# A change to a kernel

A Trainium2 kernel in raw Bass. Each change is traced through the code before it is run; then its result is given, and at the end why.

## The inputs

From the reference program:

~~~python
kernel_name = 'mk_perceiver_d1_seqx_r2_f9c0ec'
~~~

The reference program's inputs, by name, type and shape:

~~~text
x: float32 [2, 128, 512]
ctx_1024: float32 [2, 2048, 512]
mask_BxS2_bf0: bool [2, 2048]
L0_xattn_wq: float32 [512, 512]
L0_xattn_bq: float32 [512]
L0_xattn_wk: float32 [512, 512]
L0_xattn_bk: float32 [512]
L0_xattn_wv: float32 [512, 512]
L0_xattn_bv: float32 [512]
L0_xattn_wo: float32 [512, 512]
L0_xattn_bo: float32 [512]
L0_attn_Wq: float32 [512, 512]
L0_attn_bq: float32 [512]
L0_attn_Wk: float32 [512, 512]
L0_attn_bk: float32 [512]
L0_attn_Wv: float32 [512, 512]
L0_attn_bv: float32 [512]
L0_attn_Wo: float32 [512, 512]
L0_attn_bo: float32 [512]
L0_ffn_gate_w: float32 [8, 512]
L0_ffn_w1: float32 [8, 512, 512]
L0_ffn_b1: float32 [8, 512]
L0_ffn_w2: float32 [8, 512, 512]
L0_ffn_b2: float32 [8, 512]
L0_ffn_w3: float32 [8, 512, 512]
L0_ffn_b3: float32 [8, 512]
L0_ffn_sw1: float32 [512, 512]
L0_ffn_sb1: float32 [512]
L0_ffn_sw2: float32 [512, 512]
L0_ffn_sb2: float32 [512]
L0_ffn_sw3: float32 [512, 512]
L0_ffn_sb3: float32 [512]
~~~

## The kernel

This version passes the check below. Parts that the changes do not touch are left out, as marked.

~~~python
from contextlib import ExitStack
import concourse.bass as bass
from concourse import mybir
F32 = mybir.dt.float32
F32R = mybir.dt.float32r
U8 = mybir.dt.uint8
ALU = mybir.AluOpType
ACT = mybir.ActivationFunctionType
AX = mybir.AxisListType
P = 128
BANK = 512
B, T, D = 2, 128, 512
TOK = B * T
S2 = 2048
H, HD = 16, 32
IC = D // P
HPC = P // HD
SC = float(HD) ** -0.5
# ... lines 19 to 24 left out
CK = 256
# ... lines 26 to 37 left out
LOAD_C_AT = {8: 3, 14: 4, 20: 5}
TB = 3
PTS = 2 * HPC
PB = 8
KROWS = 3 * HD + 1
WARM = 11
WARM_ROWS = (5, 3)
# ... lines 45 to 50 stand in the diff
    q_dram = nc.dram_tensor("q_parts", [2, P, IC, TOK], F32, kind="Internal").ap()
    mask_dram = nc.dram_tensor("mask_row", [B, S2], F32, kind="Internal").ap()
    ctx = ExitStack()
    with ctx:
        def sb(name, shape, dt=F32, scope=ctx):
            return scope.enter_context(nc.sbuf_tensor(name, shape, dt))
        def sem(name):
            return ctx.enter_context(nc.semaphore(name))
        def f32(ap):
            return ap.bitcast(F32)
        ident = sb("ident", [P, P])
        bias_x = sb("bias_x", [P, 3, IC])
        bias_a = sb("bias_a", [P, 3, IC])
        aT = sb("aT", [P, IC, TOK])
# ... lines 65 to 76 left out
        wo_x = sb("wo_x", [P, IC, D])
        swq = sb("swq", [P, IC, D])
        x1 = sb("x1", [P, B, D])
        rb_x = sb("rb_x", [P, D])
        rb_a = sb("rb_a", [P, D])
# ... lines 82 to 87 left out
        v = sb("v", [P, KT, HS, HD], F32, att)
# ... lines 89 to 99 left out
        fac_rep = prob[:, 0, 0:2 * UNITS * HD].rearrange("p (a i l d) -> p a i l d", a=PAIRS, i=2, l=2)
        x_a = prob[:, 0, 0:B * D].rearrange("p (b d) -> p b d", b=B)
        xn_a = prob[:, 0, B * D:2 * B * D].rearrange("p (b d) -> p b d", b=B)
        xnT_a = prob[:, 1, 0:IC * TOK].rearrange("p (c t) -> p c t", c=IC)
        q_hi = prob[:, 1, IC * TOK:2 * IC * TOK].rearrange("p (c t) -> p c t", c=IC)
        wq_a = prob[:, 2, 0:IC * D].rearrange("p (c d) -> p c d", c=IC)
        q_raw = prob[:, 3, 0:IC * TOK].rearrange("p (c t) -> p c t", c=IC)
        q_lo = prob[:, 3, IC * TOK:2 * IC * TOK].rearrange("p (c t) -> p c t", c=IC)
# ... lines 108 to 111 left out
        late = ExitStack()
        self_w = ExitStack()
        swk = sb("swk", [P, IC, D], F32, self_w)
        swv = sb("swv", [P, IC, D], F32, self_w)
        swo = sb("swo", [P, IC, D], F32, self_w)
        self_w.close()
        e_hi1 = sb("e_hi1", [P, 3, IC, D], F32R, late)
# ... lines 119 to 125 stand in the diff
        xn = sb("xn", [P, B, D], F32, late)
        xnT = sb("xnT", [P, IC, TOK], F32, late)
        eraw = sb("eraw", [P, 3, IC, D], F32, late)
        e_hi0 = sb("e_hi0", [P, 3, IC, D], F32R, late)
        e_lo0 = sb("e_lo0", [P, 3, IC, D], F32R, late)
        x3_hi = sb("x3_hi", [P, IC, TOK], F32R, late)
        x3_lo = sb("x3_lo", [P, IC, TOK], F32R, late)
        sc16 = sb("sc16", [P, B, 2 * E], F32, late)
        rep16 = sb("rep16", [P, B, 2 * E], F32, late)
# ... lines 135 to 141 stand in the diff
        v_s = sb("v_s", [P, B, D], F32, self_)
        a2T = sb("a2T", [P, IC, TOK], F32, self_)
        sc_s = sb("sc_s", [P, B * HPC, IC, T], F32, self_)
        pt_s = sb("pt_s", [P, PTS, IC, T], F32, self_)
        snmx = sb("snmx", [P, B * HPC, IC], F32, self_)
        ssum = sb("ssum", [P, B * HPC, IC], F32, self_)
        srd = sb("srd", [P, B * HPC, IC], F32, self_)
        self_.close()
        e_lo1 = sb("e_lo1", [P, 3, IC, D], F32R, late)
        silu = sb("silu", [P, 2, TOK], F32, late)
        gf = sb("gf", [P, 2, TOK], F32, late)
        g_hi = sb("g_hi", [P, 2, FC, TOK], F32R, late)
        g_lo = sb("g_lo", [P, 2, FC, TOK], F32R, late)
        late.close()
        S = ctx.enter_context(nc.psum_tensor("S", [P, 4, BANK], F32))
        TP = ctx.enter_context(nc.psum_tensor("TP", [P, TB, BANK], F32))
        O = ctx.enter_context(nc.psum_tensor("O", [P, BANK], F32))
        mask_in, x_in, wq_in, bias_in = sem("mask_in"), sem("x_in"), sem("wq_in"), sem("bias_in")
        consts = sem("consts")
        ones_made = sem("ones_made")
        mask_made, mask_stored = sem("mask_made"), sem("mask_stored")
        ln_stat, ln_mv, ln_std, ln_rstd, ln_done = (sem(n) for n in ("ln_stat", "ln_mv", "ln_std", "ln_rstd", "ln_done"))
        xT_mm, xT_out = sem("xT_mm"), sem("xT_out")
        q_mm, q_made, q_hi_out, q_lo_out, q_stored = sem("q_mm"), sem("q_made"), sem("q_hi_out"), sem("q_lo_out"), sem("q_stored")
        wraw_in = [sem("wraw_in_k"), sem("wraw_in_v")]
        craw_in = [sem(f"craw_in_{n}") for n in range(CS)]
        w_hi_made, w_hi_pool, w_made = sem("w_hi_made"), sem("w_hi_pool"), sem("w_made")
        c_hi_made, c_hi_pool = sem("c_hi_made"), sem("c_hi_pool")
        c_made = [sem(f"c_made_{c}") for c in range(NCH)]
        k_mm, k_hi_out, k_out = sem("k_mm"), sem("k_hi_out"), sem("k_out")
        k_stacked = [[sem(f"k_stacked_{g}_{n}") for n in range(2)] for g in range(HPC)]
        v_mm, v_out = sem("v_mm"), sem("v_out")
        q_stacked = [sem(f"q_stacked_{o}") for o in range(OC)]
        mask_stacked = sem("mask_stacked")
        first_c, first_w, first_rest = sem("first_c"), sem("first_w"), sem("first_rest")
        s_mm, nmx_made, exp_done = sem("s_mm"), sem("nmx_made"), sem("exp_done")
        t_mm, pv_mm, o_out = sem("t_mm"), sem("pv_mm"), sem("o_out")
        pt_out = [sem("pt_out_act"), sem("pt_out_dve")]
        fac_step, fac_exp, fac_made, rb_mm = sem("fac_step"), sem("fac_exp"), sem("fac_made"), sem("rb_mm")
        o_normed, o_summed, fold_made, fold_mm, a_done = (
            sem(n) for n in ("o_normed", "o_summed", "fold_made", "fold_mm", "a_done"))
        late_w = [sem(f"late_w{i}") for i in range(5)]
        x1_in, row_in, rb_v_in, ffn_small_in = sem("x1_in"), sem("row_in"), sem("rb_v_in"), sem("ffn_small_in")
        bo_added, oproj_mm, x1_done = sem("bo_added"), sem("oproj_mm"), sem("x1_done")
        sq_mm, sk_mm, sv_mm = sem("sq_mm"), sem("sk_mm"), sem("sv_mm")
        sq_out, sk_out, sv_out, causal_made = sem("sq_out"), sem("sk_out"), sem("sv_out"), sem("causal_made")
        ss_mm, ss_max, ss_exp, ss_rd, ss_normed, sT_mm, sT_out = (
            sem(n) for n in ("ss_mm", "ss_max", "ss_exp", "ss_rd", "ss_normed", "sT_mm", "sT_out"))
        so_mm, so_out, bo2_added, oproj2_mm, x2_done = (sem(n) for n in ("so_mm", "so_out", "bo2_added", "oproj2_mm", "x2_done"))
# ... lines 191 to 196 stand in the diff
            sem(n) for n in ("h_mm", "silu_made", "g_made", "g_hi_made", "g_split", "y_mm"))
        out_stored = sem("out_stored")
        KST = 3 * 16
        QST = 3 * 16
        QSTORED = 2 * 16
        def order(s):
            ends = [("rb", s), ("normalise", s), ("oproj", 0), ("fold", s)]
# ... lines 204 to 209 left out
            out += [("K", 3), ("V", 2), ("K", 4), ("V", 3), ("S", 0), ("E", 0), ("K", 5), ("S", 1), ("E", 1),
                    ("V", 4), ("S", 2), ("E", 2), ("K", 6), ("S", 3), ("E", 3), ("K", 7), ("S", 4), ("E", 4), ("W", 0),
                    ("V", 5), ("C", 0), ("S", 5), ("E", 5), ("V", 6), ("C", 1), ("A", 0), ("A", 1), ("S", 6),
                    ("A", 2), ("A", 3), ("V", 7), ("W", 1), ("C", 2), ("E", 6), ("S", 7)]
            for g in range(BSTEPS, STAGE_STEPS):
                out += [("A", g)]
                for what, at in (("S", SCORES_AT), ("E", EXP_AT)):
# ... lines 217 to 220 left out
                if g % BSTEPS == BSTEPS - 1:
                    out += [("O", n) for n in range(g - 2 * BSTEPS + 1, g - BSTEPS + 1)]
            out += [("O", g) for g in range(STAGE_STEPS - BSTEPS, STAGE_STEPS)]
# ... lines 224 to 237 left out
        def all_experts(eng, expert):
            expert(0, 0, True, False)
            expert(1, 1, False, False)
            with eng.Fori(1, NE // 2) as k:
                expert(2 * k, 0, False, False)
                expert(2 * k + 1, 1, False, False)
            expert(NE - 1, 0, False, True)
        def e_hi(slot):
            return (e_hi0, e_hi1)[slot]
        def e_lo(slot):
            return (e_lo0, e_lo1)[slot]
        def wait_chunk(eng, s, c):
            eng.wait_ge(c_made[c], s + 1)
        def load_queries(eng, s):
            b, half = s // 2, s % 2
            for o in range(OC):
                for n, part in enumerate((0, 0, 1)):
                    eng.dma_start(f32(qst[n * HD:(n + 1) * HD, o, :, :]),
                                  q_dram[part, :, half * OC + o, b * T:(b + 1) * T].rearrange(
                                      "(g r) t -> r g t", g=HPC)).then_inc(q_stacked[o], 16)
        def load_mask(eng, b):
            eng.dma_start(f32(kst[3 * HD:KROWS, :, :, :]).rearrange("p o g k -> p (o g) k"),
                          mask_dram[b:b + 1, :].unsqueeze(1).to_broadcast([1, HS, S2])).then_inc(mask_stacked, 16)
        def v_bank(n):
            return O[:, :] if n % 2 else TP[:, 2, :]
        def oproj_bank(b):
            return 3 if b == 0 else 1
# ... lines 265 to 270 stand in the diff
        @block.sync
        def _(sp):
            def first():
                sp.dma_start(mask_u, mask).then_inc(mask_in, 16)
                sp.dma_start(craw[:, 0], ctxT[0, 0]).then_inc(craw_in[0], 16)
                sp.dma_start(x_a, x.rearrange("b t d -> t b d")).then_inc(x_in, 16)
                sp.dma_start(craw[:, 1], ctxT[0, 1]).then_inc(craw_in[1], 16)
                sp.dma_start(bias_x[:, :, :], xbias).then_inc(bias_in, 16)
                sp.dma_start(bias_a[:, :, :], abias).then_inc(bias_in, 16)
                sp.dma_start(wq_a, xwT[0]).then_inc(wq_in, 16)
                sp.dma_start(craw[:, 2], ctxT[0, 2]).then_inc(craw_in[2], 16)
                sp.wait_ge(mask_made, 5)
                sp.dma_start(mask_dram, f32(mask_r)).then_inc(mask_stored, 16)
                sp.wait_ge(mask_stored, 16)
                load_mask(sp, 0)
            def stack_keys(s, n):
                sp.wait_ge(k_hi_out, s * NCH + n + 1)
                for g in range(HPC):
                    rows = slice(g * HD, (g + 1) * HD)
                    for at, part in ((0, 0), (2 * HD, 0), (HD, 1)):
                        if g == 0 and part == 1:
                            sp.wait_ge(k_out, s * NCH + n + 1)
                        sp.dma_start(f32(kst[at:at + HD, :, g, (n - 1) * CK:(n + 1) * CK]),
                                     k_parts[n // 2 % 2][rows, part]).then_inc(k_stacked[g][n // 2 % 2], 16)
            def store_queries():
                sp.wait_ge(q_lo_out, 2)
                for n, part in enumerate((q_hi, q_lo)):
                    sp.dma_start(q_dram[n], part).then_inc(q_stored, 16)
            def stage(s):
                if s > 0:
                    sp.wait_ge(s_mm, UNITS * s)
                    load_queries(sp, s)
                    if s % 2 == 0:
                        load_mask(sp, s // 2)
# ... lines 305 to 312 left out
            sp.wait_ge(v_mm, STAGES * NCH)
            sp.dma_start(wo_x[:, :, :], xwT[3]).then_inc(late_w[0], 16)
            sp.dma_start(x1[:, :, :], x.rearrange("b t d -> t b d")).then_inc(x1_in, 16)
            sp.dma_start(rb_x[:, :], rowbias[0].partition_broadcast(P)).then_inc(row_in, 16)
            sp.dma_start(rb_a[:, :], rowbias[1].partition_broadcast(P)).then_inc(row_in, 16)
            sp.dma_start(swq[:, :, :], awT[0]).then_inc(late_w[1], 16)
            for n, (w, src) in enumerate(((swk, awT[1]), (swv, awT[2]), (swo, awT[3]))):
                sp.dma_start(w[:, :, :], src).then_inc(late_w[2 + n], 16)
# ... lines 321 to 327 stand in the diff
                    if not first_one:
                        sp.wait_ge(e_made, 3 * e + k - 2)
                    sp.dma_start(eraw[:, k], w[e] if isinstance(e, int) else w[bass.ds(e, 1)].rearrange(
# ... lines 331 to 339 stand in the diff
                n = slot(s, c)
                nc.gpsimd.tensor_tensor(c_lo[:, n], craw[:, n], f32(c_hi[:, n]), ALU.subtract).then_inc(c_made[c], 1)
            def split_c(s, c):
                n = slot(s, c)
                pool.wait_ge(craw_in[n], 16 * ((s * NCH + c) // CS + 1))
                pool.wait_ge(v_mm, s * NCH + c - CS + 1)
# ... lines 346 to 348 left out
            def split_w(s, n):
# ... lines 350 to 356 left out
                nc.gpsimd.tensor_tensor(w_lo[:, n], wraw[:, n], f32(w_hi[:, n]), ALU.subtract).then_inc(w_made, 1)
            def mask_row():
                pool.wait_ge(mask_made, 1)
                nc.gpsimd.tensor_scalar(mask_nan[:, 0:1], mask_nan[:, 0:1], -3.0e38, 10.0, ALU.mult, ALU.mult).then_inc(mask_made, 1)
                pool.wait_ge(mask_made, 2)
                nc.gpsimd.tensor_tensor(mask_nan[:, 1:2], mask_nan[:, 0:1], mask_nan[:, 0:1], ALU.subtract).then_inc(mask_made, 1)
                pool.wait_ge(mask_made, 3)
                nc.gpsimd.tensor_scalar(mask_r, mask_u, NEG, mask_nan[:, 1:2], ALU.mult, ALU.add).then_inc(mask_made, 2)
# ... lines 365 to 375 left out
            def factors(s, n):
                if n == 1:
                    pool.wait_ge(fac_step, 5 * s + 1)
                    nc.gpsimd.tensor_tensor(fac[:, :, :, :], nmin[:, :, :].unsqueeze(2).to_broadcast([P, OC, 2, HPC]),
                                            nmx[:, :, :, :], ALU.subtract).then_inc(fac_step, 1)
                elif n == 2:
                    pool.wait_ge(fac_exp, s + 1)
                    nc.gpsimd.tensor_tensor(den[:, :, :, :], den[:, :, :, :], fac[:, :, :, :], ALU.mult).then_inc(fac_step, 1)
                elif n == 3:
                    pool.wait_ge(fac_step, 5 * s + 3)
                    nc.gpsimd.tensor_tensor(dsum[:, :, :], den[:, :, 0, :], den[:, :, 1, :], ALU.add).then_inc(fac_step, 1)
                elif n >= 5:
# ... lines 388 to 390 left out
                    nc.gpsimd.tensor_tensor(
                        fac_rep[:, 2 * o:2 * o + 2, i, :, :],
                        fac[:, o, i, :].rearrange("p (a l) -> p a l", l=2).unsqueeze(3).to_broadcast([P, 2, 2, 2 * HD]),
                        nmin[:, o, :].rearrange("p (a l) -> p a l", l=2).unsqueeze(3).to_broadcast([P, 2, 2, 2 * HD]),
                        ALU.mult).then_inc(fac_made, 1)
            def constants():
                nc.gpsimd.memset(ident[:, :], 0.0).then_inc(consts, 1)
                nc.gpsimd.memset(epsc[:, :], EPS).then_inc(consts, 1)
                pool.wait_ge(consts, 2)
                nc.gpsimd.affine_select(out=ident[:, :], in_=ident[:, :], compare_op=ALU.not_equal, fill=1.0,
                                        base=0, pattern=[[-1, P]], channel_multiplier=1).then_inc(consts, 1)
            def folding():
# ... lines 403 to 405 left out
                for q in range(HPC):
                    rows = slice(q * HD, (q + 1) * HD)
                    for n in range(2):
                        at = n * 2 * HD + q // 2 * HD
                        nc.gpsimd.tensor_copy(fold[rows, n, at:at + HD], ident[rows, rows]).then_inc(fold_made, 1)
                pool.wait_ge(fold_made, 1 + 2 * HPC)
            constants()
            folding()
            mask_row()
            for c in range(1, CS):
                pool.wait_ge(c_hi_made, act_splits(0, c))
                rest_c(0, c)
# ... lines 418 to 423 stand in the diff
                                    base=0, pattern=[[-1, T]], channel_multiplier=1).then_inc(consts, 1)
            pool.wait_ge(row_in, 32)
            pool.wait_ge(ln_done, 2 * B)
            nc.gpsimd.tensor_tensor(x1[:, :, :], x1[:, :, :], rb_a[:, :].unsqueeze(1).to_broadcast([P, B, D]),
                                    ALU.add).then_inc(bo2_added, 1)
            for n in range(B * HPC):
# ... lines 430 to 435 stand in the diff
                for ic in range(IC):
                    ready(ic)
                    (ah, al), (bh, bl) = a(ic), b(ic)
                    for n, (l, r) in enumerate(((ah, bh), (ah, bl), (al, bh))):
                        mm = nc.tensor.matmul(out_ap, l, r, start=(ic == 0 and n == 0),
                                              stop=(ic == IC - 1 and n == 2))
                return mm
            def plain(out_ap, a, b):
                for ic in range(IC):
                    mm = nc.tensor.matmul(out_ap, a(ic), b(ic), start=(ic == 0), stop=(ic == IC - 1))
                return mm
            def transpose_x(n, b, src):
                pe.wait_ge(ln_done, B * n + b + 1)
                for ic in range(IC):
                    mm = nc.tensor.transpose(TP[:, b, ic * P:(ic + 1) * P], src[:, b, ic * P:(ic + 1) * P],
                                             ident[:, :])
                mm.then_inc(xT_mm, 1)
            def oproj(b):
# ... lines 454 to 458 left out
                plain(S[:, oproj_bank(b), :], lambda ic: aT[:, ic, b * T:(b + 1) * T], lambda ic: wo_x[:, ic, :]).then_inc(oproj_mm, 1)
            def transpose_queries():
                pe.wait_ge(consts, 3)
                for b in range(B):
                    pe.wait_ge(ln_done, b + 1)
                    for ic in range(IC):
                        mm = nc.tensor.transpose(S[:, b, ic * P:(ic + 1) * P], xn_a[:, b, ic * P:(ic + 1) * P],
                                                 ident[:, :])
                    mm.then_inc(xT_mm, 1)
            def project_q(n):
                if n == 0:
                    pe.wait_ge(wq_in, 16)
                    pe.wait_ge(xT_out, B)
                for o in range(2):
                    oc = 2 * n + o
                    mm = plain(S[:, 2 + n, o * TOK:(o + 1) * TOK],
                               lambda ic: wq_a[:, ic, oc * P:(oc + 1) * P], lambda ic: xnT_a[:, ic, :])
                mm.then_inc(q_mm, 1)
            def project_k(s, c):
# ... lines 478 to 483 left out
                first_one = s == 0 and c == 0
                if c == 0 and not first_one:
                    pe.wait_ge(w_made, 2 * s + 1)
                if not first_one:
# ... lines 488 to 490 left out
                for o in range(OC):
                    cols = slice(o * P, (o + 1) * P)
                    mm = products(TP[:, c % 2, o * CK:(o + 1) * CK],
                                  lambda ic: (w_hi[:, 0, ic, cols], w_lo[:, 0, ic, cols]),
                                  lambda ic: (c_hi[:, slot(s, c), ic, :], c_lo[:, slot(s, c), ic, :]),
                                  *([quarter_ready] if first_one and o == 0 else []))
                mm.then_inc(k_mm, 1)
            def project_v(s, c):
                bank = v_bank(c)
# ... lines 500 to 511 left out
            def scores(s, u):
                h, half = unit(u)
                if u == 0:
                    pe.wait_ge(q_stacked[0], QST * (s + 1))
                    pe.wait_ge(mask_stacked, 16 * (s // 2 + 1))
                    if s == 0:
                        pe.wait_ge(ones_made, 1)
                        pe.wait_ge(xT_out, B)
# ... lines 520 to 611 left out
            def self_q(b):
                pe.wait_ge(late_w[1], 16)
                pe.wait_ge(xT_out, B + b + 1)
# ... lines 615 to 626 left out
            def self_v(b):
# ... lines 628 to 630 left out
                plain(self_bank("v", b), lambda ic: xnT[:, ic, b * T:(b + 1) * T], lambda ic: swv[:, ic, :]).then_inc(sv_mm, 1)
# ... lines 632 to 650 left out
            def self_transposes(n):
# ... lines 652 to 658 left out
                for oc in range(IC):
                    mm = nc.tensor.transpose(TP[:, n % 2, oc * T:(oc + 1) * T], sc_s[:, n, oc, :], ident[:, :])
                mm.then_inc(sT_mm, 1)
            def self_times_v(b):
# ... lines 663 to 667 left out
                for oc in range(IC):
                    for g in range(HPC):
                        h = HPC * oc + g
                        mm = nc.tensor.matmul(self_bank("o", b)[g * HD:(g + 1) * HD, oc * T:(oc + 1) * T],
                                              v_s[:, b, h * HD:(h + 1) * HD], pt_s[:, HPC * b + g, oc, :],
                                              start=True, stop=True)
                mm.then_inc(so_mm, 1)
            def residual():
                pe.wait_ge(bo2_added, 1)
                pe.wait_ge(ss_exp, HPC + 2)
                nc.tensor.matmul(S[:, 1, :], ident[:, :], x1[:, 1, :], start=True, stop=False)
            def multiply_meanwhile(n):
                pe.wait_ge(ss_exp, B * HPC)
                for _n in range(n):
                    nc.tensor.matmul(S[:, 3, 0:P], ident[:, :], ident[:, :], start=True, stop=True)
            def self_oproj(b, half):
                if half == 0:
                    pe.wait_ge(late_w[4], 16)
                    pe.wait_ge(so_out, b + 1)
                    pe.wait_ge(ss_exp, HPC + b + 1)
                for ic in range(2 * half, 2 * half + 2):
                    mm = nc.tensor.matmul(S[:, b, :], a2T[:, ic, b * T:(b + 1) * T], swo[:, ic, :],
# ... lines 690 to 711 left out
            self_transposes(7)
            self_oproj(0, 1)
            self_times_v(1)
            residual()
            self_oproj(1, 0)
            self_oproj(1, 1)
            transpose_x(2, 0, xn)
# ... lines 719 to 739 stand in the diff
                    bank = up_bank(0)[:, n * TOK:(n + 1) * TOK]
                    if n == 0:
                        pe.wait_ge(x3_hi_made, B)
                    for ic in range(IC):
                        nc.tensor.matmul(bank, e_hi(slot)[:, n, ic, 0:P], x3_hi[:, ic, :], start=(ic == 0), stop=False)
                        nc.tensor.matmul(bank, e_lo(slot)[:, n, ic, 0:P], x3_hi[:, ic, :], start=False, stop=False)
                    if n == 0:
                        pe.wait_ge(x3_made, B)
                    for ic in range(IC):
                        mm = nc.tensor.matmul(bank, e_hi(slot)[:, n, ic, 0:P], x3_lo[:, ic, :], start=False, stop=(ic == IC - 1))
                return mm
            def up(e, slot, f):
                if f == 0:
                    pe.wait_ge(e_made, 3 * e + 2)
                if not isinstance(e, int) or e > 0:
                    pe.wait_ge(g_made, FC * (e - 1) + f + 1)
# ... lines 756 to 762 stand in the diff
                    return
                for n in range(2):
                    cols = slice(f * P, (f + 1) * P)
                    mm = products(up_bank(f)[:, n * TOK:(n + 1) * TOK],
                                  lambda ic: (e_hi(slot)[:, n, ic, cols], e_lo(slot)[:, n, ic, cols]),
                                  lambda ic: (x3_hi[:, ic, :], x3_lo[:, ic, :]))
                mm.then_inc(h_mm, 1)
            def down(e, slot):
                if isinstance(e, int) and e == 0:
                    pe.wait_ge(x2_done, B)
                pe.wait_ge(e_made, 3 * e + 3)
                pe.wait_ge(acc_step, B * e)
# ... lines 775 to 785 stand in the diff
                        second_biases()
                    if f == 2 and not first_one:
# ... lines 788 to 795 stand in the diff
            all_experts(pe, expert)
        @block.scalar
        def _(act):
            def load_w(s):
                for n in range(2):
                    if s > 0:
                        act.wait_ge(w_made, 2 * s)
# ... lines 803 to 831 left out
            def outputs_out(s, n):
# ... lines 833 to 835 left out
                nc.scalar.copy(oraw[:, n, :, :].rearrange("p a t -> p (a t)"), O[:, :]).then_inc(o_out, 1)
            def probabilities_out(s, g):
# ... lines 838 to 843 left out
                nc.scalar.copy(pt_of(g), TP[:, g % TB, :]).then_inc(pt_out[0], 1)
            def exps(s, u):
# ... lines 846 to 855 left out
                one = (slice(None), h // HPC, half, slice(h % HPC, h % HPC + 1))
                nc.scalar.activation(home(h), S[:, 2 * (u % 2):2 * (u % 2) + 2, :].rearrange("p n k -> p (n k)"),
                                     ACT.Exp, bias=nmx[one], accum_out=den[one]).then_inc(exp_done, 1)
            def stage(s):
                last = s == STAGES - 1
                for what, n in order(s):
# ... lines 862 to 880 left out
                    elif what == "O" and n % GSTEPS == GSTEPS - 1:
                        outputs_out(s, n // GSTEPS)
                    elif what == "F" and n == 1:
                        act.wait_ge(fac_step, 5 * s + 2)
                        nc.scalar.activation(fac[:, :, :, :], fac[:, :, :, :], ACT.Exp).then_inc(fac_exp, 1)
# ... lines 886 to 897 left out
            def split_e(e, slot, k):
                act.wait_ge(eraw_in[k], 16 * e + 16)
                if not isinstance(e, int) or e >= 2:
                    if k < 2:
                        act.wait_ge(h_mm, FC * (e - 1))
                    else:
                        act.wait_ge(y_mm, B * (e - 1))
                nc.scalar.copy(e_hi(slot)[:, k], eraw[:, k]).then_inc(e_hi_made, 1)
            def transposed_out(b):
                act.wait_ge(xT_mm, B + b + 1)
                nc.scalar.copy(xnT[:, :, b * T:(b + 1) * T],
                               TP[:, b, :].rearrange("p (c t) -> p c t", c=IC)).then_inc(xT_out, 1)
# ... lines 910 to 915 left out
            def self_exps(n):
                act.wait_ge(ss_max, n + 1)
                for oc in range(IC):
                    i = nc.scalar.activation(sc_s[:, n, oc, :], S[:, n % HPC, oc * T:(oc + 1) * T], ACT.Exp,
# ... lines 920 to 924 left out
            nc.scalar.copy(ident_r[:, :], ident[:, :]).then_inc(causal_made, 1)
# ... lines 926 to 928 left out
            nc.scalar.activation(spare[:, 1:2], epsc[:, 0:1], ACT.Exp)
# ... lines 930 to 939 left out
            for b in range(B):
                ln_sqrt(2, b)
                act.wait_ge(xT_mm, 2 * B + b + 1)
                nc.scalar.copy(x3_hi[:, :, b * T:(b + 1) * T], TP[:, b, :].rearrange("p (c t) -> p c t", c=IC)).then_inc(x3_hi_made, 1)
            act.wait_ge(oproj2_mm, B)
            for k in range(2):
# ... lines 946 to 959 stand in the diff
                    if f == 0 and (not isinstance(e, int) or e >= 2):
                        act.wait_ge(y_mm, B * (e - 1))
                    nc.scalar.copy(g_hi[:, slot, f, :], gf[:, f % 2, :]).then_inc(g_hi_made, 1)
            all_experts(act, expert)
        @block.vector
        def _(dve):
# ... lines 966 to 972 left out
            def layer_norm_rows(n, b, src, dst):
# ... lines 974 to 976 left out
                nc.vector.tensor_scalar(dst[:, b, :], src[:, b, :], mv[:, b, 0:1], rstd[:, b:b + 1],
                                        ALU.subtract, ALU.mult).then_inc(ln_done, 1)
            def transposed_out(n, b, dst):
                dve.wait_ge(xT_mm, B * n + b + 1)
                nc.vector.tensor_copy(dst[:, :, b * T:(b + 1) * T],
                                      TP[:, b, :].rearrange("p (c t) -> p c t", c=IC)).then_inc(xT_out, 1)
            def split_w():
                dve.wait_ge(w_hi_made, 1)
                nc.vector.tensor_tensor(w_lo[:, 1], wraw[:, 1], f32(w_hi[:, 1]), ALU.subtract).then_inc(w_made, 1)
            def first_quarter(ic):
                nc.vector.tensor_copy(w_hi[:, 0, ic], wraw[:, 0, ic]).then_inc(first_w, 1)
                dve.wait_ge(first_w, ic + 1)
                nc.vector.tensor_tensor(w_lo[:, 0, ic], wraw[:, 0, ic], f32(w_hi[:, 0, ic]), ALU.subtract).then_inc(
                    first_rest if ic < IC - 1 else w_made, 1)
                dve.wait_ge(first_c, ic + 1)
                nc.vector.tensor_tensor(c_lo[:, 0, ic], craw[:, 0, ic], f32(c_hi[:, 0, ic]), ALU.subtract).then_inc(
                    first_rest if ic < IC - 1 else c_made[0], 1)
            def split_c(s, c):
                n = slot(s, c)
                dve.wait_ge(c_hi_made, act_splits(s, c))
                nc.vector.tensor_tensor(c_lo[:, n], craw[:, n], f32(c_hi[:, n]), ALU.subtract).then_inc(c_made[c], 1)
            def first():
                nc.vector.memset(f32(qst[3 * HD:KROWS, :, :, :]), 1.0).then_inc(ones_made, 1)
                dve.wait_ge(mask_in, 16)
                nc.vector.tensor_reduce(mask_nan[:, 0:1], mask_u, AX.X, ALU.min).then_inc(mask_made, 1)
# ... lines 1002 to 1009 left out
            def transposed_queries():
                for b in range(B):
                    dve.wait_ge(xT_mm, b + 1)
                    nc.vector.tensor_copy(xnT_a[:, :, b * T:(b + 1) * T],
                                          S[:, b, :].rearrange("p (c t) -> p c t", c=IC)).then_inc(xT_out, 1)
            def queries_out(n):
                dve.wait_ge(q_mm, n + 1)
                for o in range(2):
                    oc = 2 * n + o
                    i = nc.vector.tensor_scalar(q_raw[:, oc, :], S[:, 2 + n, o * TOK:(o + 1) * TOK],
                                                bias_x[:, 0, oc:oc + 1], SC, ALU.add, ALU.mult)
                i.then_inc(q_made, 1)
            def split_queries(n):
                dve.wait_ge(q_hi_out, n + 1)
                nc.vector.tensor_tensor(q_lo[:, 2 * n:2 * n + 2, :].bitcast(F32R), q_raw[:, 2 * n:2 * n + 2, :],
                                        q_hi[:, 2 * n:2 * n + 2, :], ALU.subtract).then_inc(q_lo_out, 1)
            def maximum(s, u):
# ... lines 1027 to 1030 left out
                nc.vector.tensor_reduce(nmx[:, h // HPC, half, h % HPC:h % HPC + 1],
                                        S[:, 2 * (u % 2):2 * (u % 2) + 2, :].rearrange("p n k -> p (n k)"),
                                        AX.X, ALU.max, negate=True).then_inc(nmx_made, 1)
# ... lines 1034 to 1040 left out
            def keys_out(s, n):
# ... lines 1042 to 1051 left out
                part = [k_parts[n // 2 % 2][:, l, :, (n % 2) * CK:(n % 2 + 1) * CK] for l in range(2)]
# ... lines 1053 to 1063 left out
            def probabilities_out(s, g):
# ... lines 1065 to 1070 left out
                nc.vector.tensor_copy(pt_of(g), TP[:, g % TB, :]).then_inc(pt_out[1], 1)
            def normalise(s):
                dve.wait_ge(rb_mm, s + 1)
                dve.wait_ge(o_out, (s + 1) * GROUPS)
                nc.vector.tensor_tensor(oraw[:, :, :, :].rearrange("p i a t -> p (i a t)"),
                                        S[:, 0:2, :].rearrange("p n k -> p (n k)"),
                                        oraw[:, :, :, :].rearrange("p i a t -> p (i a t)"), ALU.mult).then_inc(o_normed, 1)
# ... lines 1078 to 1080 left out
                nc.vector.tensor_tensor(oraw[:, 0, :, :], oraw[:, 0, :, :], oraw[:, 1, :, :], ALU.add).then_inc(o_summed, 1)
            def folded_out(s):
                half, b = s % 2, s // 2
                dve.wait_ge(fold_mm, s + 1)
                for o in range(OC):
                    oc = half * OC + o
                    nc.vector.tensor_scalar(aT[:, oc, b * T:(b + 1) * T], S[:, 2, o * T:(o + 1) * T],
                                            bias_x[:, 2, oc:oc + 1], None, ALU.add).then_inc(a_done, 1)
            def stage(s):
                for what, n in order(s):
# ... lines 1091 to 1101 left out
                    elif what == "rb" and n == STAGES - 1:
                        dve.wait_ge(x1_in, 16)
                        dve.wait_ge(row_in, 32)
                        nc.vector.tensor_tensor(x1[:, :, :], x1[:, :, :], rb_x[:, :].unsqueeze(1).to_broadcast([P, B, D]),
                                                ALU.add).then_inc(bo_added, 1)
# ... lines 1107 to 1120 left out
            for b in range(B):
                dve.wait_ge(oproj_mm, b + 1)
                nc.vector.tensor_tensor(x1[:, b, :], S[:, oproj_bank(b), :], x1[:, b, :], ALU.add).then_inc(x1_done, 1)
                dve.wait_ge(x1_done, b + 1)
                layer_norm(1, b, x1, xn)
            def split_e(e, slot, k):
                dve.wait_ge(e_hi_made, 3 * e + k + 1)
                nc.vector.tensor_tensor(e_lo(slot)[:, k], eraw[:, k], f32(e_hi(slot)[:, k]), ALU.subtract).then_inc(e_made, 1)
            def self_queries_out(b):
                dve.wait_ge(sq_mm, b + 1)
                for oc in range(IC):
                    i = nc.vector.tensor_scalar(q_s[:, oc, b * T:(b + 1) * T], self_bank("q", b)[:, oc * T:(oc + 1) * T],
                                                bias_a[:, 0, oc:oc + 1], SC, ALU.add, ALU.mult)
                i.then_inc(sq_out, 1)
            def self_values_out(b):
# ... lines 1136 to 1138 left out
                nc.vector.tensor_tensor(v_s[:, b, :], self_bank("v", b), rb_v[:, :], ALU.add).then_inc(sv_out, 1)
            def self_max(n):
                dve.wait_ge(ss_mm, n + 1)
                nc.vector.tensor_reduce(snmx[:, n, :], S[:, n % HPC, :].rearrange("p (c t) -> p c t", c=IC), AX.X,
                                        ALU.max, negate=True).then_inc(ss_max, 1)
# ... lines 1144 to 1146 left out
            def self_pt(n):
                dve.wait_ge(sT_mm, n + 1)
                nc.vector.tensor_copy(pt_s[:, n].rearrange("p c t -> p (c t)"), TP[:, n % 2, :]).then_inc(sT_out, 1)
            def self_outputs_out(b):
                dve.wait_ge(so_mm, b + 1)
                nc.vector.tensor_copy(a2T[:, :, b * T:(b + 1) * T],
                                      self_bank("o", b).rearrange("p (c t) -> p c t", c=IC)).then_inc(so_out, 1)
            def second_sum(b):
                dve.wait_ge(bo2_added, 1)
                dve.wait_ge(oproj2_mm, b + 1)
                nc.vector.tensor_tensor(x1[:, b, :], S[:, b, :], x1[:, b, :], ALU.add).then_inc(x2_done, 1)
                dve.wait_ge(x2_done, b + 1)
            def third_rows(b):
                dve.wait_ge(x3_hi_made, b + 1)
                nc.vector.tensor_tensor(x3_lo[:, :, b * T:(b + 1) * T], TP[:, b, :].rearrange("p (c t) -> p c t", c=IC),
                                        f32(x3_hi[:, :, b * T:(b + 1) * T]), ALU.subtract).then_inc(x3_made, 1)
                transposed_out(2, b, xnT)
# ... lines 1164 to 1192 left out
            second_sum(0)
            layer_norm_stats(2, 0, x1)
            self_outputs_out(1)
            layer_norm_rows(2, 0, x1, xn)
            split_e(0, 0, 2)
            dve.wait_ge(oproj2_mm, B)
            layer_norm(2, 1, S, xn)
# ... lines 1200 to 1205 stand in the diff
                steps[0] += 1
                i.then_inc(gate_step, 1)
# ... lines 1208 to 1214 stand in the diff
            step(nc.vector.reciprocal(gsm[:, :, 2], gsm[:, :, 1]))
            split_e(1, 1, 1)
            for b in range(B):
                step(nc.vector.tensor_scalar(sc16[:, b, 0:E], sc16[:, b, 0:E], gsm[:, b, 2:3], None, ALU.mult))
                step(nc.vector.max(top8[:, b, :], sc16[:, b, 0:E]))
                step(nc.vector.memset(top8[:, b, 2:8], -1.0))
                step(nc.vector.match_replace(rep16[:, b, :], top8[:, b, :], sc16[:, b, :], 0.0))
                step(nc.vector.tensor_tensor(comb[:, b, 0:E], sc16[:, b, 0:E], rep16[:, b, 0:E], ALU.subtract))
                step(nc.vector.memset(comb[:, b, E:NE], 1.0))
            assert steps[0] == GATE_STEPS
            def second_biases():
                dve.wait_ge(x2_done, B)
                dve.wait_ge(b2_mm, 1)
                for b in range(B):
# ... lines 1229 to 1243 stand in the diff
                    dve.wait_ge(g_hi_made, FC * e + f + 1)
                    nc.vector.tensor_tensor(g_lo[:, slot, f, :], gf[:, f % 2, :], f32(g_hi[:, slot, f, :]),
                                            ALU.subtract).then_inc(g_split, 1)
                    if f == 2 and isinstance(e, int) and e == 1:
                        second_biases()
                    if f == 2 and not first_one:
                        add_expert(e - 1, 1 - slot)
                    if f < 3 and not last_one and not (first_one and f < 2):
# ... lines 1252 to 1255 left out
def kernel(**inputs):
# ... lines 1257 to 1263 left out
    def cols(v):
# ... lines 1265 to 1271 left out
    data = {
        "x": a["x"], "ctxT": ctxT, "mask": a["mask_BxS2_bf0"],
        "xwT": lin([x + "wq", x + "wk", x + "wv", x + "wo"]),
        "xbias": cols(np.stack([a[x + "bq"], a[x + "bk"], a[x + "bv"]])),
        "awT": lin([s + "Wq", s + "Wk", s + "Wv", s + "Wo"]),
        "abias": cols(np.stack([a[s + "bq"], a[s + "bk"], a[s + "bv"]])),
# ... lines 1278 to 1280 left out
        "eb": cols(np.stack([experts("b1", "sb1"), experts("b3", "sb3")])),
        "eb2": experts("b2", "sb2"),
# ... lines 1283 to 1289 left out
    args.append(nc.dram_tensor("out", (B, T, D), F32, kind="ExternalOutput").ap())
# ... lines 1291 to 1293 left out
~~~

## The check

Each version is built for the chip and then run in the instruction-level simulator with its race detector on. The run must end, and the outputs must be finite and agree with the reference within bounds. A version can fail by a data race, a semaphore race, a deadlock, NaN or inf, wrong values, a read of memory that it has not written, or a refusal by the build. The simulator fills memory that was never written with NaN and refuses most reads of bytes that still belong to an earlier tile.

## Change 1, to the kernel above

~~~diff
--- before.py
+++ after.py
@@ -45,6 +45,7 @@
 E = 8
 NE = E + 1
 GATE_STEPS = 3 + 6 * B
+KG = 3 * HD
 FC = 4
 def perceiver_kernel(nc, x, ctxT, mask, xwT, xbias, awT, abias, rowbias, gateT,
                      w1, w3, w2, eb, eb2, out):
@@ -119,7 +120,10 @@
         rb_v = sb("rb_v", [P, D], F32, late)
         gw = sb("gw", [P, IC, E], F32, late)
         ebs = sb("ebs", [P, 2, NE, FC], F32, late)
-        b2s = sb("b2s", [NE, D], F32, late)
+        b2s = sb("b2s", [KG, D], F32, late)
+        b2p = sb("b2p", [KG, D], F32R, late)
+        combp = sb("combp", [P, B, KG], F32R, late)
+        logitsT = sb("logitsT", [E, TOK], F32, late)
         causal = sb("causal", [P, T], F32, late)
         causal_r = sb("causal_r", [P, T], F32R, late)
         ident_r = sb("ident_r", [P, P], F32R, late)
@@ -135,7 +139,7 @@
         top8 = sb("top8", [P, B, 8], F32, late)
         gsm = sb("gsm", [P, B, 4], F32, late)
         comb = sb("comb", [P, B, NE], F32, late)
-        combT = sb("combT", [NE, TOK], F32, late)
+        combT = sb("combT", [KG, TOK], F32R, late)
         self_ = ExitStack()
         q_s = sb("q_s", [P, IC, TOK], F32, self_)
         k_s = sb("k_s", [P, IC, TOK], F32, self_)
@@ -191,6 +195,9 @@
         x3_hi_made, x3_made = sem("x3_hi_made"), sem("x3_made")
         gate_mm, gate_step, gate_exp, combT_mm, combT_out, b2_mm, acc_step = (
             sem(n) for n in ("gate_mm", "gate_step", "gate_exp", "combT_mm", "combT_out", "b2_mm", "acc_step"))
+        b2_in = sem("b2_in")
+        logits_mm, logits_out, parts_zero, b2_split, comb_split = (
+            sem(n) for n in ("logits_mm", "logits_out", "parts_zero", "b2_split", "comb_split"))
         eraw_in = [sem(f"eraw_in_{n}") for n in ("w1", "w3", "w2")]
         e_hi_made, e_made = sem("e_hi_made"), sem("e_made")
         h_mm, silu_made, g_made, g_hi_made, g_split, y_mm = (
@@ -265,6 +272,10 @@
         def self_bank(what, b):
             bank = {"x": (0, 1), "q": (2, 1), "k": (3, 2), "v": (0, 3), "o": (2, 3)}[what][b]
             return TP[:, bank, :] if bank < 3 else O[:, :]
+        def down_parts(e, slot, b):
+            if isinstance(e, int) and e == NE - 1 and b == B - 1:
+                return [(2 * slot + b + 2 * n, slice(n * D // 2, (n + 1) * D // 2)) for n in range(2)]
+            return [(2 * slot + b, slice(0, D))]
         def up_bank(f):
             return TP[:, f, :] if f < 3 else O[:, :]
         block = ctx.enter_context(nc.Block())
@@ -321,7 +332,9 @@
             sp.dma_start(rb_v[:, :], rowbias[2].partition_broadcast(P)).then_inc(rb_v_in, 16)
             sp.dma_start(gw[:, :, :], gateT).then_inc(ffn_small_in, 16)
             sp.dma_start(ebs[:, :, :, :], eb).then_inc(ffn_small_in, 16)
-            sp.dma_start(b2s[:, :], eb2).then_inc(ffn_small_in, 16)
+            sp.wait_ge(parts_zero, 1)
+            for part in range(3):
+                sp.dma_start(b2s[part * HD:part * HD + NE, :], eb2).then_inc(b2_in, 16)
             sp.wait_ge(s_mm, STAGES * UNITS)
             def expert(e, slot, first_one, last_one):
                 for k, w in enumerate((w1, w3, w2)):
@@ -331,9 +344,10 @@
                         "e p c d -> (e p) c d")).then_inc(eraw_in[k], 16)
             all_experts(sp, expert)
             for b in range(B):
-                sp.wait_ge(acc_step, B * NE + b + 1)
-                sp.dma_start(out[b], x1[:, b, :]).then_inc(out_stored, 16)
-            sp.wait_ge(out_stored, 16 * B)
+                for n, (_bank, cols) in enumerate(down_parts(NE - 1, 0, b)):
+                    sp.wait_ge(acc_step, B * NE + b + n + 1)
+                    sp.dma_start(out[b][:, cols], x1[:, b, cols]).then_inc(out_stored, 16)
+            sp.wait_ge(out_stored, 16 * (B + 1))
         @block.gpsimd
         def _(pool):
             def rest_c(s, c):
@@ -418,6 +432,7 @@
             for s in range(STAGES):
                 stage(s)
             pool.wait_ge(v_mm, STAGES * NCH)
+            nc.gpsimd.memset(b2s[:, :], 0.0).then_inc(parts_zero, 1)
             nc.gpsimd.memset(causal[:, :], 0.0).then_inc(consts, 1)
             pool.wait_ge(consts, 4)
             nc.gpsimd.affine_select(out=causal[:, :], in_=causal[:, :], compare_op=ALU.is_ge, fill=NEG,
@@ -430,6 +445,19 @@
                 pool.wait_ge(ss_rd, n + 1)
                 nc.gpsimd.tensor_tensor(sc_s[:, n], sc_s[:, n], srd[:, n, :].unsqueeze(2).to_broadcast([P, IC, T]),
                                         ALU.mult).then_inc(ss_normed, 1)
+            pool.wait_ge(b2_in, 48)
+            nc.gpsimd.tensor_copy(b2p[:, :], b2s[:, :]).then_inc(b2_split, 1)
+            pool.wait_ge(b2_split, 1)
+            third = slice(2 * HD, KG)
+            nc.gpsimd.tensor_tensor(b2p[third, :], b2s[third, :], f32(b2p[third, :]), ALU.subtract).then_inc(b2_split, 1)
+            pool.wait_ge(b2_split, 2)
+            nc.gpsimd.memset(f32(combp[:, :, :]), 0.0).then_inc(parts_zero, 1)
+            pool.wait_ge(parts_zero, 2)
+            pool.wait_ge(gate_step, GATE_STEPS)
+            for part in (0, 2):
+                nc.gpsimd.tensor_copy(combp[:, :, part * HD:part * HD + NE], comb[:, :, :]).then_inc(comb_split, 1)
+            pool.wait_ge(comb_split, 2)
+            nc.gpsimd.tensor_tensor(combp[:, :, HD:HD + NE], comb[:, :, :], f32(combp[:, :, 0:NE]), ALU.subtract).then_inc(comb_split, 1)
         @block.tensor
         def _(pe):
             def products(out_ap, a, b, ready=lambda ic: None):
@@ -719,21 +747,26 @@
             multiply_meanwhile(WARM_ROWS[0])
             transpose_x(2, 1, xn)
             multiply_meanwhile(WARM_ROWS[1])
+            def gate_logits():
+                pe.wait_ge(ffn_small_in, 32)
+                pe.wait_ge(xT_out, 3 * B)
+                pe.wait_ge(so_out, B)
+                plain(O[0:E, 0:TOK], lambda ic: gw[:, ic, :], lambda ic: xnT[:, ic, :]).then_inc(logits_mm, 1)
             def gate():
-                pe.wait_ge(ffn_small_in, 48)
-                pe.wait_ge(xT_out, 3 * B)
+                pe.wait_ge(logits_out, 1)
                 for b in range(B):
-                    mm = plain(TP[:, 2, b * E:(b + 1) * E], lambda ic: xnT[:, ic, b * T:(b + 1) * T], lambda ic: gw[:, ic, :])
+                    mm = nc.tensor.transpose(O[:, TOK + b * E:TOK + (b + 1) * E], logitsT[:, b * T:(b + 1) * T], ident[0:E, 0:E])
                 mm.then_inc(gate_mm, 1)
             def weights_transposed():
-                pe.wait_ge(gate_step, GATE_STEPS)
+                pe.wait_ge(comb_split, 3)
                 for b in range(B):
-                    mm = nc.tensor.transpose(S[0:NE, 0, b * T:(b + 1) * T], comb[:, b, :], ident[:, :])
+                    mm = nc.tensor.transpose(S[0:KG, 0, b * T:(b + 1) * T], f32(combp[:, b, :]), ident[:, :])
                 mm.then_inc(combT_mm, 1)
             def second_biases():
                 pe.wait_ge(combT_out, 1)
+                pe.wait_ge(b2_split, 2)
                 for b in range(B):
-                    mm = nc.tensor.matmul(S[:, B + b, :], combT[:, b * T:(b + 1) * T], b2s[:, :], start=True, stop=True)
+                    mm = nc.tensor.matmul(S[:, B + b, :], combT[:, b * T:(b + 1) * T], b2p[:, :], start=True, stop=True)
                 mm.then_inc(b2_mm, 1)
             def first_up(slot):
                 for n in range(2):
@@ -756,7 +789,7 @@
                 else:
                     if f < B:
                         pe.wait_ge(xT_out, 2 * B + f + 1)
-                    if f == 2:
+                    if f == 3:
                         pe.wait_ge(gate_exp, B)
                 if f == 0 and isinstance(e, int) and e == 0:
                     first_up(slot).then_inc(h_mm, 1)
@@ -775,11 +808,12 @@
                 def inner_ready(ic):
                     pe.wait_ge(g_split, FC * e + ic + 1)
                 for b in range(B):
-                    mm = products(S[:, 2 * slot + b, :],
-                                  lambda ic: (g_hi[:, slot, ic, b * T:(b + 1) * T], g_lo[:, slot, ic, b * T:(b + 1) * T]),
-                                  lambda ic: (e_hi(slot)[:, 2, ic, :], e_lo(slot)[:, 2, ic, :]),
-                                  *([inner_ready] if b == 0 else []))
-                    mm.then_inc(y_mm, 1)
+                    for bank, cols in down_parts(e, slot, b):
+                        mm = products(S[:, bank, cols],
+                                      lambda ic: (g_hi[:, slot, ic, b * T:(b + 1) * T], g_lo[:, slot, ic, b * T:(b + 1) * T]),
+                                      lambda ic: (e_hi(slot)[:, 2, ic, cols], e_lo(slot)[:, 2, ic, cols]),
+                                      *([inner_ready] if b == 0 else []))
+                        mm.then_inc(y_mm, 1)
             def expert(e, slot, first_one, last_one):
                 for f in range(FC):
                     if f == 2 and isinstance(e, int) and e == 1:
@@ -788,8 +822,10 @@
                         down(e - 1, 1 - slot)
                     up(e, slot, f)
                     if f == 0 and first_one:
+                        gate_logits()
+                    if f == 1 and first_one:
                         gate()
-                    if f == 2 and first_one:
+                    if f == 0 and isinstance(e, int) and e == 1:
                         weights_transposed()
                 if last_one:
                     down(e, slot)
@@ -946,14 +982,14 @@
                 split_e(1, 1, k)
             act.wait_ge(gate_step, 1)
             for b in range(B):
-                nc.scalar.activation(sc16[:, b, 0:E], TP[:, 2, b * E:(b + 1) * E], ACT.Exp,
+                nc.scalar.activation(sc16[:, b, 0:E], O[:, TOK + b * E:TOK + (b + 1) * E], ACT.Exp,
                                      bias=gsm[:, b, 0:1], accum_out=gsm[:, b, 1:2]).then_inc(gate_exp, 1)
             def expert(e, slot, first_one, last_one):
                 for f in range(FC):
                     if f < 3 and not last_one and not (first_one and f < 2):
                         split_e(e + 1, 1 - slot, f)
                     act.wait_ge(h_mm, FC * e + f + 1)
-                    act.wait_ge(ffn_small_in, 48)
+                    act.wait_ge(ffn_small_in, 32)
                     nc.scalar.activation(silu[:, f % 2, :], up_bank(f)[:, 0:TOK], ACT.Silu,
                                          bias=ebs[:, 0, bass.ds(e, 1), f]).then_inc(silu_made, 1)
                     act.wait_ge(g_made, FC * e + f + 1)
@@ -1200,6 +1236,8 @@
             for b in range(B):
                 third_rows(b)
             nc.vector.tensor_copy(x1[:, 1, :], S[:, 1, :]).then_inc(x2_done, 1)
+            dve.wait_ge(logits_mm, 1)
+            nc.vector.tensor_copy(logitsT[:, :], O[0:E, 0:TOK]).then_inc(logits_out, 1)
             split_e(1, 1, 0)
             steps = [0]
             def step(i):
@@ -1208,7 +1246,7 @@
                 dve.wait_ge(gate_step, steps[0])
             dve.wait_ge(gate_mm, 1)
             for b in range(B):
-                i = nc.vector.tensor_reduce(gsm[:, b, 0:1], TP[:, 2, b * E:(b + 1) * E], AX.X, ALU.max, negate=True)
+                i = nc.vector.tensor_reduce(gsm[:, b, 0:1], O[:, TOK + b * E:TOK + (b + 1) * E], AX.X, ALU.max, negate=True)
             step(i)
             dve.wait_ge(gate_exp, B)
             step(nc.vector.memset(sc16[:, :, E:2 * E], -1.0))
@@ -1229,15 +1267,16 @@
                     nc.vector.tensor_tensor(x1[:, b, :], S[:, B + b, :], x1[:, b, :], ALU.add).then_inc(acc_step, 1)
             def add_expert(e, slot):
                 for b in range(B):
-                    dve.wait_ge(y_mm, B * e + b + 1)
                     dve.wait_ge(acc_step, B * (e + 1))
-                    nc.vector.scalar_tensor_tensor(x1[:, b, :], S[:, 2 * slot + b, :], comb[:, b, bass.ds(e, 1)],
-                                                   x1[:, b, :], ALU.mult, ALU.add).then_inc(acc_step, 1)
+                    for n, (bank, cols) in enumerate(down_parts(e, slot, b)):
+                        dve.wait_ge(y_mm, B * e + b + n + 1)
+                        nc.vector.scalar_tensor_tensor(x1[:, b, cols], S[:, bank, cols], comb[:, b, bass.ds(e, 1)],
+                                                       x1[:, b, cols], ALU.mult, ALU.add).then_inc(acc_step, 1)
             def expert(e, slot, first_one, last_one):
                 for f in range(FC):
-                    if f == 3 and first_one:
+                    if f == 1 and isinstance(e, int) and e == 1:
                         dve.wait_ge(combT_mm, 1)
-                        nc.vector.tensor_copy(combT[:, :], S[0:NE, 0, 0:TOK]).then_inc(combT_out, 1)
+                        nc.vector.tensor_copy(combT[:, :], S[0:KG, 0, 0:TOK]).then_inc(combT_out, 1)
                     dve.wait_ge(silu_made, FC * e + f + 1)
                     nc.vector.scalar_tensor_tensor(gf[:, f % 2, :], up_bank(f)[:, TOK:2 * TOK], ebs[:, 1, bass.ds(e, 1), f],
                                                    silu[:, f % 2, :], ALU.add, ALU.mult).then_inc(g_made, 1)
~~~

### Trace

1. Hunks in order.
 - `KG` = 96.
 - `b2s` becomes [96, D]. New `b2p`, `combp`, `logitsT`. `combT` becomes [96, TOK] in F32R.
 - New semaphores `b2_in`, `logits_mm`, `logits_out`, `parts_zero`, `b2_split`, `comb_split`.
 - `down_parts` splits the last expert's b=1 output over banks 1 and 3.
 - Sync: waits `parts_zero`, loads `eb2` three times, and stores the output in three pieces.
 - Pool: zeroes `b2s`, then builds `b2p` and `combp`.
 - PE: `gate_logits` into O, `gate` as transposes in O, `weights_transposed` moved to expert 1 f=0, `gate_exp` wait moved to f=3, `down` over parts.
 - ACT: gate exps read O; `ffn_small_in` count is 32.
 - DVE: logits copy, reduction from O, parts in `add_expert`, `combT` copy moved to expert 1 f=1.

2. Space. Growth per partition is b2p 2048 + combp 2·96·4 = 768 + logitsT 1024 = 3840 bytes; b2s and combT only gain partitions.
 - Printed late tensors: 24576 (under e_hi1) + 9888 (rb_v to ident_r) + 91560 (xn to combT) + 49536 (self_ set, larger than the 45056 of e_lo1 to g_lo) = 175560.
 - Printed permanent tensors sum to 29280. Together 204840, against about 208 KiB.
 - The tensors of lines 65 to 76 and 82 to 87 are left out, so the total cannot be formed. At least about 8 KB remains for them. No fault is shown.

3. Shifted addresses. Late tensors alias attention buffers, and causal, xn and eraw move up 3840 bytes. The attention layout is left out. `causal` is still written after `v_mm` reaches STAGES·NCH. `eraw` now also follows `parts_zero`, hence the end of Pool's stages. The printed lines show no collision.

4. `b2s` and `b2p`. Does anything read unwritten rows?
 - Pool memsets all 96 rows and increments parts_zero to 1.
 - Sync waits 1, then loads rows 0-8, 32-40 and 64-72, giving b2_in 48.
 - Pool waits 48, copies all rows to b2p, waits b2_split 1, then rewrites rows 64-95 as b2s minus the rounded copy, elementwise in place.
 - b2p is (hi, hi, lo), every row written. PE waits `b2_split` 2.

5. Could Sync's new wait close a cycle? Pool reaches the memset after its stages and v_mm. What those stages need from Sync is issued above that wait. No cycle is visible; only the `b2s` and eraw loads are delayed.

6. `combp`. The memset takes parts_zero to 2, which is awaited. GATE_STEPS = 15 is awaited: reduce, memset, reciprocal, then 6 per batch. Copies fill columns 0-8 and 64-72. After comb_split 2, columns 32-40 get comb − hi.
 - The layout is (hi, lo, hi). Against (hi, hi, lo) it gives hi·hi + lo·hi + hi·lo, the three-product split.
 - The skill's GPSIMD page warns that consecutive Pool instructions do not order the cores; a wait stands before every dependent Pool read here. No Pool operand is in PSUM.

7. Bank O at the first expert. PE order is up(0) in TP0, gate_logits, up(1) in TP1, gate, up(2) in TP2, up(3) in O.
 - O last held self output b=1; `pe.wait_ge(so_out, B)` covers DVE's read.
 - gw is [128,8] stationary and xnT [128,256] moving, giving [8,256]. The wait `ffn_small_in` 32 equals two remaining loads of 16, and xT_out 6 covers both xnT halves.
 - DVE copies after `logits_mm`; gate waits `logits_out`. It transposes [8,128] with an 8×8 identity to [128,8] at columns 256 and 264.
 - DVE reduces after gate_mm, ACT exps follow gate_step 1, and PE's up(3) waits gate_exp 2. No two engines are left in O together.

8. TP bank 2. The old wait at f=2 is gone. Its gate tenant is gone too, and its last tenant, self output b=0, was read before so_out 2, which PE already awaited.

9. Does DVE's wait on `logits_mm` stall? PE's first up needs e_made 2, x3_made 2 and xT_out 5, all produced by DVE above that wait. `split_e(1,1,0)` follows and needs only ACT. It proceeds.

10. The moved transposition.
 - PE at expert 1: up(1,·,0) waits g_made 1 and e_made 5. DVE supplies both: the two splits of expert 1 precede its expert loop.
 - PE then waits comb_split 3, whose Pool chain needs only gate_step and b2_in. It writes S[0:96, bank 0, 0:256].
 - DVE at expert 1 f=1 waits combT_mm, copies, and increments combT_out.
 - PE at f=2 runs second_biases first, which waits combT_out, and only then down(0) into banks 0 and 1. The bank-0 read is finished by then.
 - Earlier bank-0 readers on DVE precede the gate steps.
 - ACT's split of expert 2, k=2, waits y_mm 2, given by down(0) before up(1,·,2). No cycle.
 - combT [96,128] and b2p [96,512] are both F32R, start at partition 0, and fill one bank.

11. The last expert, e=8, slot 0. b=0 uses bank 0; b=1 uses bank 1 columns 0-255 and bank 3 columns 256-511. Bank 3 belonged to expert 7, b=1. Can PE overwrite it before DVE reads it?
 - `pe.wait_ge(acc_step, B * e)` asks for 16. After the second biases (2) and experts 0-6 (14) it is 16, so expert 7 is not covered by this wait.
 - But down(8) at b=0 runs inner_ready(3), waiting g_split 36. DVE issues add_expert(7) at expert 8 f=2, before the f=3 g_lo that makes 36. The skill's VectorE page says the next op does not start until the pipe empties, and its TensorE page calls the DVE queue strict FIFO. The f=3 subtraction therefore follows that read.
 - PE reaches bank 3 after the b=0 matmuls, in order. The overwrite is ordered.

12. Tail counts. Before down(8), y_mm is 16; the three parts make 17, 18, 19. DVE waits 17 (b=0), 18 and 19. acc_step starts at 18 and becomes 19, 20, 21. Sync waits 18+1, 18+2, 18+3. out_stored totals 48 = 16·3. For other experts down_parts returns one part with the old bank. Dynamic e fails isinstance, so the expert calls in the Fori body keep two increments each.
 - Part matmuls stream 256 columns; the halves meet at 256 and cover D.
 - The final add_expert call is in left-out lines.

13. Weighing. No certain fault was found. The riskiest new access is the bank-3 write of the last expert, closed by `pe.wait_ge(g_split, FC * e + ic + 1)` at ic=3. What remains is the unseen SBUF layout after a 3840-byte shift, as space or as aliasing. The forecast is that the version passes.

Verdict before the run: it passes the check (chance of passing: 82 in 100).

### Result

The version passed the check.

## Why change 1 passed

A near version failed with a data race:

~~~text
RaceCondition: Serialization hazard (Pool instruction with Q7 core 0 writing SBUF partitions 64-79 then Pool instruction with Q7 core 4 writing SBUF partitions 64-79): the earlier instruction is Pool instruction #95 and engine Pool is only synchronized with Pool instructions through #94 when the current instruction issues; two Q7 cores both reading, or both writing, the same 16 SBUF partitions at the same time can corrupt data and hang the Pool engine (seen on trn2 hardware). Make the Pool engine wait for the earlier instruction's completion before it issues the current one.
Earlier instruction:
[cut]
~~~

From that version to this one:

~~~diff
--- before.py
+++ after.py
@@ -451,4 +451,5 @@
             third = slice(2 * HD, KG)
             nc.gpsimd.tensor_tensor(b2p[third, :], b2s[third, :], f32(b2p[third, :]), ALU.subtract).then_inc(b2_split, 1)
+            pool.wait_ge(b2_split, 2)
             nc.gpsimd.memset(f32(combp[:, :, :]), 0.0).then_inc(parts_zero, 1)
             pool.wait_ge(parts_zero, 2)
~~~

The weakest place is on Pool, between two instructions that share no data. `nc.gpsimd.tensor_tensor(b2p[third, :], ...)` works on `third = slice(2 * HD, KG)`, partitions 64 to 95. The Q7 cores count from the operand's start, so core 0 serves 64-79 and core 1 serves 80-95. The next Pool instruction, `nc.gpsimd.memset(f32(combp[:, :, :]), 0.0)`, starts at partition 0 on all 128, so core 4 serves 64-79.

Program order does not hold core 4 back until core 0 has finished. The line `pool.wait_ge(b2_split, 2)` does: the copy and the subtraction each add 1, so the memset is issued only after the subtraction completes.

The near version lacks exactly that line. Its message names core 0 writing 64-79, then core 4 writing 64-79, with Pool synchronized only through #94. Instruction #95 is likely the subtraction and the later one the memset.

The deciding rule, two cores on the same 16 partitions, comes from the message. The GPSIMD page supports the part that consecutive Pool instructions are no barrier between cores.

Elsewhere the shift of start is also covered: `pool.wait_ge(b2_split, 1)` precedes the subtraction, and `pool.wait_ge(fold_made, 1 + 2 * HPC)` follows the fold copies, whose rows start at multiples of 32.

On a chip. No chip run of this version is shown, and a pass in the simulator leaves that open.

The trace in hindsight. The forecast was right. 

Steps 7, 10 and 11 carried it, on the order in bank O, bank 0 and bank 3. The recount holds: 175560 and 204840 bytes, `g_split` 36, `acc_step` 19, 20, 21.

Step 6 missed the riskiest place. It tested Pool only for "every dependent Pool read", while subtraction and memset depend on nothing of each other. Step 4 placed the `b2_split` 2 wait only on PE and never listed Pool's own. Step 13 then called the bank-3 write the riskiest new access, though the near version failed on Pool. Step 11 quotes the VectorE page without its exception, that a next op which is not held starts earlier; its order rests on the strict FIFO queue.

Steps 2, 3 and 5 leaned on left-out lines; the pass settles space, aliasing and cycles for this build and simulator.

To carry over. When a Pool instruction starts at a partition other than 0 and sits beside one that starts elsewhere, map the Q7 cores of each from its own start, and look for a completion wait wherever different cores meet the same 16 partitions, even if the buffers are unrelated.
